# A change to a kernel

A Trainium2 kernel in Tile. Each change is traced through the code before it is run; then its result is given, and at the end why.

## The inputs

From the reference program:

~~~python
kernel_name = 'mk_cond_resid_d2_seqx_r4_e79b26'
~~~

The reference program's inputs, by name, type and shape:

~~~text
x: float32 [2, 1024, 256]
cond_1024: float32 [2, 256]
L0_cond_W_in: float32 [256, 256]
L0_cond_b_in: float32 [256]
L0_cond_Wih0: float32 [768, 256]
L0_cond_Whh0: float32 [768, 256]
L0_cond_bih0: float32 [768]
L0_cond_bhh0: float32 [768]
L0_cond_Wih1: float32 [768, 256]
L0_cond_Whh1: float32 [768, 256]
L0_cond_bih1: float32 [768]
L0_cond_bhh1: float32 [768]
L0_cond_W_out: float32 [256, 256]
L0_cond_b_out: float32 [256]
L0_cond_W_gate: float32 [256, 256]
L0_cond_b_gate: float32 [256]
L1_cond_router_W: float32 [512, 8]
L1_cond_router_bias: float32 [8]
L1_cond_w1: float32 [256, 512]
L1_cond_w3: float32 [256, 512]
L1_cond_w2: float32 [512, 256]
L1_cond_W1e: float32 [8, 256, 256]
L1_cond_W2e: float32 [8, 256, 256]
~~~

## The kernel

This version passes the check below. Parts that the changes do not touch are left out, as marked.

~~~python
from contextlib import ExitStack
import concourse.bass as bass
import concourse.tile as tile
from concourse import mybir
from concourse.masks import make_identity
from concourse._compat import with_exitstack
FP = mybir.dt.float32
BF = mybir.dt.bfloat16
I32 = mybir.dt.int32
F16 = mybir.dt.float16
AF = mybir.ActivationFunctionType
ALU = mybir.AluOpType
AX = mybir.AxisListType
PSUM = bass.MemoryType.PSUM
P = 128
B = 2
T = 1024
D = 256
KD = D // P
N = B * T
HS = 512
KS = HS // P
E = 8
Q = 4
U = D // Q
WIDE = 6 * U + 8
R = P // Q
J = R // B
S = T // J
AHEAD = (64, 44)
TOL = 2.0**-18
TB = 512
MB = 256
NT = N // P
BIG = 3.0e38
NB = 2 * NT + E - 1
IDS = 8
NW = -(-NB // IDS)
EARLY = 2
B_IN, B_OUT, B_GATE, COND, RBIAS = 0, 2, 4, 6, 10
PACKED = 18
@with_exitstack
def gru_moe(ctx, tc, xT, vec, bias, w_in, wih0, whh0, wih1, whh1, w_out, w_gate, router, w1, w3, w2, w1e, w2e, out):
    nc = tc.nc
    const = ctx.enter_context(tc.tile_pool(name="const", bufs=1))
    def weights(src, k, m, name, pool=const):
        t = pool.tile([P, k, m], FP, name=name)
        nc.sync.dma_start(out=t, in_=src.rearrange("(k p) m -> p k m", p=P))
        return t
    def by_sum(ps):
        return ps[:, 0 : 6 * U].rearrange("p (u c) -> p c u", c=6)
    def cols(i):
        return slice(R * i, R * (i + 1))
    vec_sb = const.tile([P, PACKED], FP, name="vec_sb")
    nc.scalar.dma_start(out=vec_sb, in_=vec)
    w_in_sb = weights(w_in, KD, D, "w_in_sb")
    x_sb = const.tile([P, KD, N], FP, name="x_sb")
    xT_v = xT.rearrange("(k p) n -> p k n", p=P)
    def load_x(n0):
        for k in range(KD):
            nc.sync.dma_start(out=x_sb[:, k, n0 : n0 + TB], in_=xT_v[:, k, n0 : n0 + TB])
    load_x(0)
    hs1 = const.tile([P, KD, N], FP, name="h1")
    count = const.tile([P, 1], I32, name="count")
    ones = const.tile([P, 1], FP, name="ones")
    nc.vector.memset(ones, 1.0)
    warm = const.tile([P, 1], FP, name="warm")
    nc.scalar.activation(warm, ones, AF.Sigmoid)
    mix_bias = const.tile([P, KD, B], FP, name="mix_bias")
    for k in range(KD):
        nc.vector.tensor_scalar(
            mix_bias[:, k, :],
            vec_sb[:, COND + k * B : COND + (k + 1) * B],
            vec_sb[:, B_IN + k : B_IN + k + 1],
            None,
            ALU.add,
        )
    class Steps:
        def __init__(self, stack, tag, on_pe, less_z):
            def pool(name, **kw):
                return stack.enter_context(tc.tile_pool(name=name + tag, **kw))
            self.gru_only = gru_only = pool("gru_only", bufs=1)
            self.edge = edge = pool("edge", bufs=1)
            self.step_pool = pool("step", bufs=3)
            self.p_step, self.p_mix = pool("p_step", bufs=1, space=PSUM), pool("p_mix", bufs=2, space=PSUM)
            self.sums, self.rows, self.states, self.starts, self.start_rows = ({} for _ in range(5))
            both = []
            for layer in range(2):
                t = edge.tile([P, 2, 3, U], FP, name=f"both{layer}")
                for q in range(Q):
                    nc.scalar.dma_start(
                        out=t[cols(q)].rearrange("p i g u -> p (i g u)"),
                        in_=bias[layer, q : q + 1, :].to_broadcast([R, 2 * 3 * U]),
                    )
                both.append(t)
            wih0_sb = weights(wih0, KD, 3 * D, "wih0_sb", gru_only)
            whh0_sb = weights(whh0, KD, 3 * D, "whh0_sb", gru_only)
            wih1_sb = weights(wih1, KD, 3 * D, "wih1_sb", gru_only)
            whh1_sb = weights(whh1, KD, 3 * D, "whh1_sb", gru_only)
            self.wih, self.whh = (wih0_sb, wih1_sb), (whh0_sb, whh1_sb)
            if less_z:
                for t, i, engine in (
                    (wih0_sb, 1, nc.vector),
# ... lines 104 to 106 left out
                ):
                    part = t.rearrange("p k (q g u) -> p (k q) g u", q=Q, g=3)[:, :, i, :]
                    engine.tensor_scalar(part, part, -1.0, None, ALU.mult)
            self.picks = gru_only.tile([P, Q, R], BF, name="picks")
            nc.gpsimd.memset(self.picks, 0.0)
            for q in range(Q):
                nc.gpsimd.memset(self.picks[32 * q : 32 * q + 3, q, :], 1.0)
            upto = gru_only.tile([P, 3], FP, name="upto")
# ... lines 115 to 118 left out
            only = gru_only.tile([P, 3], FP, name="only")
            nc.vector.tensor_copy(only, upto)
            nc.vector.tensor_tensor(only[:, 1:3], upto[:, 1:3], upto[:, 0:2], ALU.subtract)
            self.parts, self.sum_bias = {}, []
            for layer in range(2):
                bt = gru_only.tile([P, 4, U], FP, name=f"bt{layer}")
                self.sum_bias.append(bt)
                nc.vector.tensor_copy(bt[:, 0, :], both[layer][:, 1, 2, :])
                nc.vector.tensor_tensor(bt[:, 1:3, :], both[layer][:, 0, 0:2, :], both[layer][:, 1, 0:2, :], ALU.add)
                nc.vector.tensor_copy(bt[:, 3, :], both[layer][:, 0, 2, :])
                if less_z:
                    nc.vector.tensor_scalar(bt[:, 2, :], bt[:, 2, :], -1.0, None, ALU.mult)
                if layer not in on_pe:
                    continue
                part = gru_only.tile([P, 4, U], BF, name=f"part{layer}")
                for i in range(3):
                    rounded = edge.tile([P, 4, U], BF, name=f"rounded{layer}{i}")
                    nc.vector.tensor_copy(rounded, bt)
                    if i < 2:
                        rest = edge.tile([P, 4, U], FP, name=f"rest{layer}{i}")
                        nc.vector.tensor_tensor(rest, bt, rounded, ALU.subtract)
                        bt = rest
                    if i == 0:
                        nc.vector.tensor_scalar(part, rounded, only[:, 0:1], None, ALU.mult)
                    else:
                        nc.vector.scalar_tensor_tensor(part, rounded, only[:, i : i + 1], part, ALU.mult, ALU.add)
                self.parts[layer] = part
            self.mixed_pool = pool("mixed", bufs=2)
        def mix(self, n0):
            mixed = self.mixed_pool.tile([P, KD, MB], FP, name="mixed")
            def piece(m):
                ps = self.p_mix.tile([P, MB], FP, name="ps_mix")
                def products():
                    for k in range(KD):
                        ins = nc.tensor.matmul(
                            out=ps,
                            lhsT=w_in_sb[:, k, m * P : (m + 1) * P],
                            rhs=x_sb[:, k, n0 : n0 + MB],
                            start=(k == 0),
                            stop=(k == KD - 1),
                        )
                        if k == 0:
                            tc.keep_in_program_order(ins)
                def rest():
                    of = ps.rearrange("p (s b j) -> p s b j", b=B, j=J)
                    to = mixed[:, m, :].rearrange("p (s b j) -> p s b j", b=B, j=J)
                    for b in range(B):
                        tc.keep_in_program_order(
                            nc.scalar.activation(
                                to[:, :, b, :], of[:, :, b, :], AF.Tanh, bias=mix_bias[:, m, b : b + 1]
                            )
                        )
                return products, rest
            return mixed, [piece(m) for m in range(KD)]
        def times_input(self, layer, out, given, start):
            for k in range(KD):
                for q in range(Q):
                    ins = nc.tensor.matmul(
                        out=out[cols(q), :, :],
                        lhsT=given(k),
                        rhs=self.wih[layer][:, k, q * 3 * U : (q + 1) * 3 * U].rearrange("p (g u) -> p g u", g=3),
                        start=start and k == 0,
                        stop=start and k == KD - 1,
                        tile_position=(0, 32 * q),
                    )
                    if start and k == 0 and q == 0:
                        tc.keep_in_program_order(ins)
        def begin(self, layer, given):
            ps = self.sums[layer] = self.p_step.tile([P, WIDE], FP, name=f"ps_step{layer}", bufs=2)
            for q in range(Q):
                nc.tensor.matmul(
                    out=by_sum(ps)[cols(q), 0:4, :],
                    lhsT=self.picks[:, q, :],
                    rhs=self.parts[layer],
                    start=True,
                    stop=False,
                    tile_position=(0, 32 * q),
                )
            self.times_input(layer, by_sum(ps)[:, 1:4, :], given, False)
        def add_state(self, layer, given_by_act=False):
            for k in range(KD):
                for q in range(Q):
                    nc.tensor.matmul(
                        out=by_sum(self.sums[layer])[cols(q), 0:3, :],
                        lhsT=self.states[layer][:, k, :],
                        rhs=self.whh[layer][:, k, q * 3 * U : (q + 1) * 3 * U].rearrange("p (g u) -> p g u", g=3),
                        start=False,
                        stop=(k == KD - 1),
                        tile_position=(0, 32 * q),
                        skip_group_check=given_by_act,
                    )
        def finish(self, layer, to):
            ps, h = self.sums[layer], self.rows[layer]
            def new(name, width=U):
                return self.step_pool.tile([P, width], FP, name=f"{name}{layer}")
            a, s, n, zh, zn, row = (new(name) for name in ("a", "s", "n", "zh", "zn", "row"))
            sums = by_sum(ps)
            r, z = new("r"), new("z")
            nc.scalar.activation(r, sums[:, 1, :], AF.Sigmoid)
            nc.scalar.activation(z, sums[:, 2, :], AF.Sigmoid)
            nc.vector.tensor_tensor(a, sums[:, 0, :], r, ALU.mult)
            nc.vector.tensor_tensor(s, a, sums[:, 3, :], ALU.add)
            nc.scalar.activation(n, s, AF.Tanh)
            nc.vector.tensor_tensor(zh, z, h, ALU.mult)
            nc.vector.scalar_tensor_tensor(zn, z, 1.0, n, ALU.subtract, ALU.mult)
            nc.vector.tensor_tensor(row, zh, zn, ALU.subtract)
            nc.vector.transpose(to, row)
            self.rows[layer], self.states[layer] = row, to
        def finish_scanned(self, layer, to, tick):
            ps, h = self.sums[layer], self.rows[layer]
            sums = by_sum(ps)
            gates = self.gates[layer][tick % 2]
            nc.scalar.activation(gates[:, :, :, 1], sums[:, 1:3, :], AF.Sigmoid)
            s = ps[:, 4 : 4 + 6 * U : 3]
            nc.vector.tensor_tensor_scan(
                s,
                gates[:, 0, :, :].rearrange("p u i -> p (u i)"),
                ps[:, 0 : 6 * U : 3],
                0.0,
                ALU.mult,
                ALU.add,
            )
            n = self.n_pool.tile([P, U, 2], FP, name=f"n{layer}")
            nc.scalar.activation(n[:, :, 0], s[:, 1 : 2 * U : 2], AF.Tanh, scale=-1.0)
            tc.keep_in_program_order(
                nc.vector.scalar_tensor_tensor(n[:, :, 1], gates[:, 1, :, 1], 1.0, h, ALU.subtract, ALU.mult)
            )
            row = self.step_pool.tile([P, U, 2], FP, name=f"row{layer}")
            nc.vector.tensor_tensor_scan(
                row.rearrange("p u i -> p (u i)"),
                gates[:, 1, :, :].rearrange("p u i -> p (u i)"),
                n.rearrange("p u i -> p (u i)"),
                0.0,
                ALU.mult,
                ALU.subtract,
            )
            nc.vector.transpose(to, row[:, :, 1])
            self.rows[layer], self.states[layer] = row[:, :, 1], to
    later = {}
    def load_later():
        for name, src, k, m in (
            ("w_gate", w_gate, KD, D),
            ("w_out", w_out, KD, D),
            ("router", router, 2 * KD, E),
            ("w1", w1, KD, HS),
            ("w3", w3, KD, HS),
            ("w2", w2, KS, D),
            ("w1e", w1e, E * KD, D),
            ("w2e", w2e, E * KD, D),
        ):
            later[name] = weights(src, k, m, name + "_sb")
    with ExitStack() as stack:
        g = Steps(stack, "", on_pe=(1,), less_z=True)
        g.gates = [
            [g.gru_only.tile([P, 2, U, 2], FP, name=f"gates{layer}{i}") for i in range(2)] for layer in range(2)
        ]
        for pair in g.gates:
            for t in pair:
                nc.gpsimd.memset(t, 0.0)
        g.n_pool = g.step_pool
        for n0 in range(TB, N, TB):
            load_x(n0)
        load_later()
        edge = g.edge
        h0_pool = stack.enter_context(tc.tile_pool(name="h0", bufs=4))
        p_in = stack.enter_context(tc.tile_pool(name="p_in", bufs=2, space=PSUM))
        zero_state = g.gru_only.tile([P, KD, R], FP, name="zero_state")
        nc.vector.memset(zero_state, 0.0)
        zero_row = g.gru_only.tile([P, U], FP, name="zero_row")
        nc.vector.memset(zero_row, 0.0)
        inputs = g.gru_only.tile([P, S, 4, U], FP, name="inputs")
        nc.vector.tensor_copy(inputs[:, :, 0, :], g.sum_bias[0][:, 0, :].unsqueeze(1).to_broadcast([P, S, U]))
        def input_pair(i):
            ps = p_in.tile([P, 2, 4, U], FP, name="ps_in")
            def piece(j):
                def products():
                    at = (i + j) * R % MB
                    mixed = mixes[(i + j) * R // MB]
                    g.times_input(
                        0, ps[:, j, 1:4, :], lambda k: mixed[:, k, at : at + R], True
                    )
                def rest():
                    if j:
                        tc.keep_in_program_order(
                            nc.vector.tensor_tensor(
                                inputs[:, i : i + 2, 1:4, :],
                                ps[:, :, 1:4, :],
                                g.sum_bias[0][:, 1:4, :].unsqueeze(1).to_broadcast([P, 2, 3, U]),
                                ALU.add,
                            )
                        )
                return products, rest
            return [piece(j) for j in range(2)]
        banks = [g.p_step.tile([P, WIDE], FP, name=f"ps_step0{i}") for i in range(2)]
        zeros = g.gru_only.tile([P, 6 * U], BF, name="zeros")
        nc.vector.memset(zeros, 0.0)
        for bank in banks:
            for q in range(Q):
                nc.tensor.matmul(
                    out=bank[cols(q), 0 : 6 * U],
                    lhsT=zeros[:, 0:R],
                    rhs=zeros,
                    start=True,
                    stop=True,
                    tile_position=(0, 32 * q),
                )
        def given(layer, name, end):
            t = edge.tile([P, KD, R], FP, name=f"{name}{layer}")
            nc.gpsimd.memset(t, 0.0)
            for b in range(B):
                nc.vector.tensor_copy(t[:, :, b * J + 1 : (b + 1) * J], end[:, :, b * J : (b + 1) * J - 1])
            return t
        def turned(state, name):
            t = edge.tile([P, U], FP, name=name)
            nc.vector.transpose(t, state.rearrange("p k r -> p (k r)"))
            return t
        def fit(layer):
            off = edge.tile([P, KD, R], FP, name=f"off{layer}")
            nc.vector.tensor_tensor(off, given(layer, "end", g.states[layer]), g.starts[layer], ALU.subtract)
            off = turned(off, f"off_row{layer}")
            most = edge.tile([P, 2], FP, name=f"most{layer}")
            nc.vector.tensor_reduce(most[:, 0:1], off, AX.X, ALU.max, apply_absolute_value=True)
            nc.vector.tensor_reduce(most[:, 1:2], g.start_rows[layer], AX.X, ALU.max, apply_absolute_value=True)
            t = edge.tile([P, 1], FP, name=f"fit{layer}")
            nc.vector.scalar_tensor_tensor(t, most[:, 1:2], TOL, most[:, 0:1], ALU.mult, ALU.is_ge)
            return t
        def position(layer, tick):
            return tick - AHEAD[0] - layer
        def runs(layer, tick):
            return -AHEAD[layer] <= position(layer, tick) < S
        begun = set()
        def begin_at(layer, tick):
            if not runs(layer, tick) or (layer, tick) in begun:
                return
            begun.add((layer, tick))
            if layer:
                fed = h0[tick - 1]
                g.begin(1, lambda k: fed[:, k, :])
            else:
                g.sums[0] = banks[tick % 2]
                nc.scalar.copy(by_sum(banks[tick % 2])[:, 0:4, :], inputs[:, position(0, tick) % S, :, :])
        fits, h0 = [], {}
        mixes = {}
        def mix_pieces():
            for i, n0 in enumerate(range(0, N, MB)):
                mixes[i], pieces = g.mix(n0)
                yield from pieces
        def input_pieces():
            for i in range(0, S, 2):
                yield from input_pair(i)
        mixing, making = mix_pieces(), input_pieces()
        def take(pieces, n):
            return [p for _, p in zip(range(n), pieces)]
        def work_of(tick):
            alone = AHEAD[0] - AHEAD[1]
            if tick < alone:
                return take(mixing, 2) if tick % 4 == 2 else take(making, 2)
            if tick < alone + 4:
                return take(mixing, 1)
            return take(making, 1)
        def do(pieces, part):
            for piece in pieces:
                piece[part]()
        for piece in take(mixing, 2) + take(making, 4):
            for part in piece:
                part()
        last = None
        for tick in range(AHEAD[0] + S + 1):
            now = [layer for layer in range(2) if runs(layer, tick)]
            for layer in now:
                if layer not in g.states:
                    g.states[layer], g.rows[layer] = zero_state, zero_row
                elif position(layer, tick) == 0:
                    g.starts[layer] = g.states[layer] = given(layer, "start", g.states[layer])
                    g.start_rows[layer] = g.rows[layer] = turned(g.starts[layer], f"start_row{layer}")
            for layer in now:
                begin_at(layer, tick)
                g.add_state(layer, layer == 0)
                work = work_of(tick) if layer == 0 else []
                do(work, 0)
                if last is not None:
                    begin_at(*last)
                if layer:
                    to = hs1[:, :, cols(position(1, tick) % S)]
                else:
                    to = h0[tick] = h0_pool.tile([P, KD, R], FP, name="h0")
                g.finish_scanned(layer, to, tick)
                do(work, 1)
                last = (layer, tick + 1)
                if len(now) == 1:
                    begin_at(*last)
            for layer in now:
                if position(layer, tick) == S - 1:
                    fits.append(fit(layer))
        nc.vector.tensor_tensor(fits[0], fits[0], fits[1], ALU.mult)
        ps = g.p_mix.tile([P, 1], FP, name="ps_fit", tag="ps_mix")
        nc.tensor.matmul(out=ps[0:1, :], lhsT=fits[0], rhs=ones, start=True, stop=True)
        nc.vector.tensor_copy(count[0:1, :], ps[0:1, :])
    gate = const.tile([P, KD, B], FP, name="gate")
    with tc.tile_pool(name="p_gate", bufs=1, space=PSUM) as p_gate:
        ps = p_gate.tile([P, KD, B], FP, name="ps_gate")
        for m in range(KD):
            for k in range(KD):
                nc.tensor.matmul(
                    out=ps[:, m, :],
                    lhsT=later["w_gate"][:, k, m * P : (m + 1) * P],
# ... lines 425 to 428 left out
        for m in range(KD):
            nc.scalar.activation(gate[:, m, :], ps[:, m, :], AF.Sigmoid, bias=vec_sb[:, B_GATE + m : B_GATE + m + 1])
        nc.vector.tensor_scalar(gate, gate, 1.0, None, ALU.add)
    ident = const.tile([P, P], FP, name="ident")
    make_identity(nc, ident)
    cond_b = const.tile([P, KD, P // R, B, J], FP, name="cond_b")
    for k in range(KD):
        for b in range(B):
            i = COND + k * B + b
            nc.vector.tensor_copy(
                cond_b[:, k, :, b, :], vec_sb[:, i : i + 1].unsqueeze(2).to_broadcast([P, P // R, J])
            )
    moe(tc, "", hs1, x_sb, gate, cond_b, ident, vec_sb, later, out)
    n_fit = nc.values_load(count[0:1, 0:1], min_val=0, max_val=P)
    with tc.If(n_fit < P):
        with ExitStack() as stack:
            g = Steps(stack, "_turn", on_pe=(0, 1), less_z=False)
            for n0 in range(0, N, TB):
                load_x(n0)
            all_mixed = g.gru_only.tile([P, KD, N], FP, name="all_mixed")
            for n0 in range(0, N, MB):
                mixed, pieces = g.mix(n0)
                for piece in pieces:
                    for part in piece:
                        part()
                nc.vector.tensor_copy(all_mixed[:, :, n0 : n0 + MB], mixed)
            turn_rows = [g.edge.tile([P, U], FP, name=f"turn_row{layer}") for layer in range(2)]
            turn_states = [g.edge.tile([P, KD, R], FP, name=f"turn_state{layer}") for layer in range(2)]
            column = g.edge.tile([P, KD, R], FP, name="column")
            for t in (*turn_rows, *turn_states, column):
                nc.vector.memset(t, 0.0)
            with tc.For_i(0, T, 1) as t:
                chunk = t >> (S.bit_length() - 1)
                chunk.max_val = J - 1
# ... lines 463 to 466 left out
                for layer in range(2):
                    g.rows[layer], g.states[layer] = turn_rows[layer], turn_states[layer]
                    g.begin(layer, lambda k: (column, turn_states[0])[layer][:, k, :])
                    g.add_state(layer)
                    g.finish(layer, turn_states[layer])
                    nc.vector.tensor_copy(turn_rows[layer], g.rows[layer])
                for b in range(B):
                    for k in range(KD):
                        nc.vector.tensor_copy(hs1[:, k, bass.ds(n + b * J, 1)], turn_states[1][:, k, b : b + 1])
        moe(tc, "_turn", hs1, x_sb, gate, cond_b, ident, vec_sb, later, out)
@with_exitstack
def moe(ctx, tc, tag, h1, x_sb, gate, cond_b, ident, vec_sb, later, out):
# ... lines 479 to 482 left out
    def pool(name, **kw):
        return tc.tile_pool(name=name + tag, **kw)
# ... lines 485 to 487 left out
    route = ctx.enter_context(pool("route", bufs=1))
    rows = ctx.enter_context(pool("rows", bufs=32))
    p_any = ctx.enter_context(pool("p_any", bufs=7, space=PSUM))
    p_few = ctx.enter_context(pool("p_few", bufs=1, space=PSUM))
    x1 = x_sb
    base = post.tile([P, NT, D], FP, name="base")
    given = dram.tile([N, D], FP, name="given")
    back = dram.tile([NB * P, D], FP, name="back")
    more = post.tile([P, KS - KD, N], FP, name="more")
    def hid(m, n):
        return h1[:, m, n] if m < KD else more[:, m - KD, n]
    def bank(name):
        return p_any.tile([P, TB], FP, name=name, tag="bank")
    few = p_few.tile([P, TB], FP, name="few")
# ... lines 502 to 506 left out
    def ramp(name, columns, step, per_partition=0, dtype=FP):
        t = route.tile([P, columns], I32, name=name + "_i")
        nc.gpsimd.iota(t, pattern=[[step, columns]], base=0, channel_multiplier=per_partition)
        f = route.tile([P, columns], dtype, name=name)
        nc.gpsimd.tensor_copy(f, t)
        return f
# ... lines 513 to 516 left out
    before = route.tile([P, P], BF, name="before")
# ... lines 518 to 521 left out
    every = route.tile([P, P], BF, name="every")
    nc.gpsimd.memset(every, 1.0)
    running = route.tile([P, E, NT], FP, name="running")
    nc.gpsimd.memset(running, 1.0)
    nc.gpsimd.memset(running[:, :, 0:1], 0.0)
    adding = route.tile([P, E], FP, name="adding")
    nc.gpsimd.memset(adding, 1.0)
    power = route.tile([P, IDS], FP, name="power")
    for i in range(IDS):
        nc.gpsimd.memset(power[:, i : i + 1], float(8**i))
    owner = route.tile([P, NW, IDS], FP, name="owner")
    nc.gpsimd.memset(owner, 0.0)
    for k in range(KD):
        nc.tensor.matmul(
            out=of_cond,
            lhsT=cond_b[:, k, :, :, :].rearrange("p s b j -> p (s b j)"),
# ... lines 538 to 541 left out
    context = route.tile([P, E], FP, name="context")
    nc.vector.tensor_copy(context, of_cond)
    for blk in range(N // TB):
        n0 = blk * TB
        gated = wk.tile([P, KD, TB], FP, name="gated")
        for k in range(KD):
            nc.vector.tensor_tensor(
                gated[:, k, :].rearrange("p (s b j) -> p s b j", b=B, j=J),
                h1[:, k, n0 : n0 + TB].rearrange("p (s b j) -> p s b j", b=B, j=J),
                gate[:, k, :].unsqueeze(1).unsqueeze(3).to_broadcast([P, TB // R, B, J]),
                ALU.mult,
            )
        for m in range(KD):
            ps = bank("ps_x1")
            for k in range(KD):
                nc.tensor.matmul(
                    out=ps,
                    lhsT=w_out_sb[:, k, m * P : (m + 1) * P],
# ... lines 560 to 563 left out
            nc.vector.scalar_tensor_tensor(
# ... lines 565 to 567 left out
                x_sb[:, m, n0 : n0 + TB],
                ALU.add,
                ALU.add,
            )
        for j in range(n0 // P, (n0 + TB) // P):
            for k in range(KD):
                nc.tensor.matmul(
                    out=logits[:, j, :],
                    lhsT=x1[:, k, j * P : (j + 1) * P],
# ... lines 577 to 580 left out
        for j in range(n0 // P, (n0 + TB) // P, 2):
            ps = bank("ps_tok").rearrange("p (i d) -> p i d", i=2)
            for i in range(2):
                for k in range(KD):
                    nc.tensor.transpose(ps[:, i, k * P : (k + 1) * P], x1[:, k, (j + i) * P : (j + i + 1) * P], ident)
            nc.scalar.copy(base[:, j : j + 2, :], ps)
        nc.sync.dma_start(
            out=given[n0 : n0 + TB, :].rearrange("(j p) d -> p j d", p=P), in_=base[:, n0 // P : (n0 + TB) // P, :]
        )
    def rt(name, *shape, dtype=FP):
        return route.tile([P, *(shape or (NT, E))], dtype, name=name)
    def wide(t):
        return t.to_broadcast([P, NT, E])
    iota = expert.unsqueeze(1).to_broadcast([P, NT, E])
    raw = rt("raw")
    nc.vector.tensor_tensor(raw, logits, context.unsqueeze(1).to_broadcast([P, NT, E]), ALU.add)
    s = rt("s")
    nc.scalar.activation(s, raw, AF.Sigmoid)
    sel = rt("sel")
    nc.vector.tensor_tensor(sel, s, vec_sb[:, RBIAS : RBIAS + E].unsqueeze(1).to_broadcast([P, NT, E]), ALU.add)
    chosen = []
    for i in range(2):
        top = rt(f"top{i}", NT, 1)
        nc.vector.tensor_reduce(top, sel, AX.X, ALU.max)
        at = rt(f"at{i}")
        nc.vector.tensor_tensor(at, sel, wide(top), ALU.is_equal)
        place = rt(f"place{i}")
        nc.vector.scalar_tensor_tensor(place, iota, float(E), at, ALU.subtract, ALU.mult)
        first = rt(f"first{i}", NT, 1)
        nc.vector.tensor_reduce(first, place, AX.X, ALU.min)
        nc.vector.tensor_scalar(first, first, float(E), None, ALU.add)
        one = rt(f"one{i}")
        nc.vector.tensor_tensor(one, iota, wide(first), ALU.is_equal)
        chosen.append(one)
        if i == 0:
            rest = rt("rest")
            nc.vector.scalar_tensor_tensor(rest, one, -BIG, sel, ALU.mult, ALU.add)
            sel = rest
    both = rt("both", dtype=BF)
    nc.vector.tensor_tensor(both, chosen[0], chosen[1], ALU.add)
    for to, which in ((ps_all.rearrange("p (e t) -> p e t", e=E), every), (ps_before, before)):
        nc.tensor.matmul(out=to, lhsT=which, rhs=both.rearrange("p t e -> p e t"), start=True, stop=True)
    upto = rt("upto", E, NT)
    nc.vector.tensor_tensor_scan(
        upto.rearrange("p e t -> p (e t)"), running.rearrange("p e t -> p (e t)"), ps_all, 0.0, ALU.mult, ALU.add
    )
    whole = rt("whole", E, dtype=I32)
    nc.vector.tensor_scalar(whole, upto[:, :, NT - 1], float(P - 1), None, ALU.add)
    nc.vector.tensor_scalar(whole, whole, -P, None, ALU.bitwise_and)
    size = rt("size", E)
    nc.vector.tensor_copy(size, whole)
    end = rt("end", E)
    nc.vector.tensor_tensor_scan(end, adding, size, 0.0, ALU.mult, ALU.add)
    start = rt("start", E)
    nc.vector.tensor_tensor(start, end, size, ALU.subtract)
    slot = rt("slot", E, NT)
    nc.vector.tensor_tensor(slot, upto, ps_all.rearrange("p (e t) -> p e t", e=E), ALU.subtract)
    nc.vector.tensor_tensor(slot, slot, ps_before, ALU.add)
    nc.vector.tensor_tensor(slot, slot, start.unsqueeze(2).to_broadcast([P, E, NT]), ALU.add)
    slot_of = rt("slot_of", 2, NT)
    for c in range(2):
        own = rt(f"own{c}")
        nc.vector.tensor_tensor(own, chosen[c], slot.rearrange("p e t -> p t e"), ALU.mult)
        nc.vector.tensor_reduce(slot_of[:, c, :].unsqueeze(2), own, AX.X, ALU.add)
    slots = rt("slots", 2, NT, dtype=I32)
    nc.vector.tensor_copy(slots, slot_of)
    block = rt("block", 2, NT, dtype=I32)
    nc.vector.tensor_scalar(block, slots, -P, None, ALU.bitwise_and)
    high = rt("high", 2, NT)
    nc.vector.tensor_copy(high, block)
    low = rt("low", 2, NT)
    nc.vector.tensor_tensor(low, slot_of, high, ALU.subtract)
    in_block = rt("in_block", 2, NT, NB, dtype=F16)
    at_lane = rt("at_lane", 2, NT, P, dtype=F16)
    for c in range(2):
        nc.vector.tensor_tensor(
            in_block[:, c, :, :],
            block_start.unsqueeze(1).to_broadcast([P, NT, NB]),
            high[:, c, :].unsqueeze(2).to_broadcast([P, NT, NB]),
            ALU.is_equal,
        )
        nc.vector.tensor_tensor(
            in_block[:, c, :, :],
            in_block[:, c, :, :],
            token.unsqueeze(2).to_broadcast([P, NT, NB]),
            ALU.mult,
        )
        nc.vector.tensor_tensor(
            at_lane[:, c, :, :],
            lane.unsqueeze(1).to_broadcast([P, NT, P]),
            low[:, c, :].unsqueeze(2).to_broadcast([P, NT, P]),
            ALU.is_equal,
        )
    for c in range(2):
        for t in range(NT):
            nc.tensor.matmul(
                out=ps_pick,
                lhsT=at_lane[:, c, t, :],
# ... lines 679 to 719 left out
    def shared_hidden(blk):
        n0 = blk * TB
        for m in range(KS):
# ... lines 723 to 732 left out
            sig = wk.tile([P, TB], FP, name="sig")
            nc.scalar.activation(sig, pa, AF.Sigmoid)
            silu = wk.tile([P, TB], FP, name="silu")
# ... lines 736 to 739 left out
    def turned(of, name):
        ps = bank("ps_" + name)[:, 0:D].rearrange("p (k r) -> p k r", k=KD)
        for k in range(KD):
            nc.tensor.transpose(ps[:, k, :], of[:, k * P : (k + 1) * P], ident)
        t = wk.tile([P, KD, P], FP, name=name, bufs=3)
        nc.vector.tensor_copy(t, ps)
        return t
    def product(of, weights_sb, e, name):
        ps = bank("ps_" + name)[:, 0:D]
        for k in range(KD):
            nc.tensor.matmul(
                out=ps,
                lhsT=of[:, k, :],
                rhs=weights_sb[:, bass.ds(e * KD + k, 1), :],
                start=(k == 0),
                stop=(k == KD - 1),
            )
        return ps
# ... lines 758 to 773 left out
    def fetch(i):
        xg = rows.tile([P, D], FP, name="xg", tag="row")
        nc.gpsimd.indirect_dma_start(
            out=xg,
            out_offset=None,
            in_=given[:, :],
            in_offset=bass.IndirectOffsetOnAxis(ap=pick[:, i : i + 1], axis=0),
        )
        xT[i] = turned(xg, "xT")
    def first(i):
        ps = product(xT.pop(i), w1e_sb, owner_of(i), "h")
        he[i] = wk.tile([P, D], FP, name="he", bufs=3)
        nc.scalar.activation(he[i], ps, AF.Gelu)
    def second(i):
        ps = product(hT.pop(i), w2e_sb, owner_of(i), "y")
        y = wk.tile([P, D], FP, name="y", bufs=3)
        nc.scalar.copy(y, ps)
        nc.sync.dma_start(out=back[i * P : (i + 1) * P, :], in_=y)
    def turn(i):
        hT[i] = turned(he.pop(i), "hT")
    for i in range(-3, NB + 1):
        for do, at in ((first, i + 1), (second, i - 1), (turn, i), (fetch, i + 3)):
# ... lines 796 to 799 left out
    for j in range(NT):
        ps = bank("ps_s")[:, 0:D]
# ... lines 802 to 806 left out
        o = wk.tile([P, D], FP, name="o")
        for c in range(2):
            yb = rows.tile([P, D], FP, name="yb", tag="row")
# ... lines 810 to 819 left out
def kernel(**inputs):
# ... lines 821 to 823 left out
    a = {name: np.asarray(v) for name, v in inputs.items()}
    def cols(v):
        return v.reshape(-1, P).T
    def quarters(v, order=(0, 1, 2)):
        return v.reshape(-1, 3, Q, U)[:, list(order)].swapaxes(1, 2).reshape(-1, 3 * D)
    def states(v):
        return v.reshape(Q, KD, R, -1).swapaxes(0, 1).reshape(D, -1)
    vec = np.concatenate(
# ... lines 832 to 836 left out
    def wih(i):
        return quarters(a[f"L0_cond_Wih{i}"].T)
    def whh(i):
        return states(quarters(a[f"L0_cond_Whh{i}"].T, (2, 0, 1)))
    bias = np.stack(
        [np.concatenate([quarters(a[f"L0_cond_b{n}{i}"]).reshape(Q, 3 * U) for n in ("ih", "hh")], 1) for i in range(2)]
    )
    given = {
        "xT": a["x"].reshape(B, J, S, D).transpose(3, 2, 0, 1).reshape(D, N),
        "vec": vec,
        "bias": bias,
        "w_in": a["L0_cond_W_in"].T,
        "wih0": wih(0),
# ... lines 850 to 863 left out
    for name, v in given.items():
        v = np.ascontiguousarray(v)
        arrays[f"in_{name}"] = v
        args.append(nc.dram_tensor(f"in_{name}", v.shape, mybir.dt.from_np(v.dtype), kind="ExternalInput").ap())
    args.append(nc.dram_tensor("out_dram", (N, D), FP, kind="ExternalOutput").ap())
# ... lines 869 to 873 left out
~~~

## The check

Each version is built for the chip and then run in the instruction-level simulator with its race detector on. The run must end, and the outputs must be finite and agree with the reference within bounds. A version can fail by a data race, a semaphore race, a deadlock, NaN or inf, wrong values, a read of memory that it has not written, or a refusal by the build. The simulator fills memory that was never written with NaN and refuses most reads of bytes that still belong to an earlier tile. Tile gives a tile its slot at its first write; tiles of one tag take their slots in the order in which the code first writes them, while other ready work may be reordered; a deadlock over slots is found when the kernel is built.

## Change 1, to the kernel above

~~~diff
--- before.py
+++ after.py
@@ -28,6 +28,7 @@
 J = R // B
 S = T // J
 AHEAD = (64, 44)
+LAG = 2
 TOL = 2.0**-18
 TB = 512
 MB = 256
@@ -150,39 +151,32 @@
                 ps = self.p_mix.tile([P, MB], FP, name="ps_mix")
                 def products():
                     for k in range(KD):
-                        ins = nc.tensor.matmul(
+                        nc.tensor.matmul(
                             out=ps,
                             lhsT=w_in_sb[:, k, m * P : (m + 1) * P],
                             rhs=x_sb[:, k, n0 : n0 + MB],
                             start=(k == 0),
                             stop=(k == KD - 1),
                         )
-                        if k == 0:
-                            tc.keep_in_program_order(ins)
                 def rest():
                     of = ps.rearrange("p (s b j) -> p s b j", b=B, j=J)
                     to = mixed[:, m, :].rearrange("p (s b j) -> p s b j", b=B, j=J)
                     for b in range(B):
-                        tc.keep_in_program_order(
-                            nc.scalar.activation(
-                                to[:, :, b, :], of[:, :, b, :], AF.Tanh, bias=mix_bias[:, m, b : b + 1]
-                            )
-                        )
+                        nc.scalar.activation(to[:, :, b, :], of[:, :, b, :], AF.Tanh, bias=mix_bias[:, m, b : b + 1])
                 return products, rest
             return mixed, [piece(m) for m in range(KD)]
-        def times_input(self, layer, out, given, start):
+        def times_input(self, layer, out, given, start, given_by_act=False):
             for k in range(KD):
                 for q in range(Q):
-                    ins = nc.tensor.matmul(
+                    nc.tensor.matmul(
                         out=out[cols(q), :, :],
                         lhsT=given(k),
                         rhs=self.wih[layer][:, k, q * 3 * U : (q + 1) * 3 * U].rearrange("p (g u) -> p g u", g=3),
                         start=start and k == 0,
                         stop=start and k == KD - 1,
                         tile_position=(0, 32 * q),
+                        skip_group_check=given_by_act,
                     )
-                    if start and k == 0 and q == 0:
-                        tc.keep_in_program_order(ins)
         def begin(self, layer, given):
             ps = self.sums[layer] = self.p_step.tile([P, WIDE], FP, name=f"ps_step{layer}", bufs=2)
             for q in range(Q):
@@ -224,7 +218,7 @@
             nc.vector.tensor_tensor(row, zh, zn, ALU.subtract)
             nc.vector.transpose(to, row)
             self.rows[layer], self.states[layer] = row, to
-        def finish_scanned(self, layer, to, tick):
+        def finish_scanned(self, layer, to, tick, after_n, between):
             ps, h = self.sums[layer], self.rows[layer]
             sums = by_sum(ps)
             gates = self.gates[layer][tick % 2]
@@ -238,11 +232,11 @@
                 ALU.mult,
                 ALU.add,
             )
-            n = self.n_pool.tile([P, U, 2], FP, name=f"n{layer}")
+            n = self.step_pool.tile([P, U, 2], FP, name=f"n{layer}")
             nc.scalar.activation(n[:, :, 0], s[:, 1 : 2 * U : 2], AF.Tanh, scale=-1.0)
-            tc.keep_in_program_order(
-                nc.vector.scalar_tensor_tensor(n[:, :, 1], gates[:, 1, :, 1], 1.0, h, ALU.subtract, ALU.mult)
-            )
+            after_n()
+            nc.vector.scalar_tensor_tensor(n[:, :, 1], gates[:, 1, :, 1], 1.0, h, ALU.subtract, ALU.mult)
+            between()
             row = self.step_pool.tile([P, U, 2], FP, name=f"row{layer}")
             nc.vector.tensor_tensor_scan(
                 row.rearrange("p u i -> p (u i)"),
@@ -268,14 +262,13 @@
         ):
             later[name] = weights(src, k, m, name + "_sb")
     with ExitStack() as stack:
-        g = Steps(stack, "", on_pe=(1,), less_z=True)
+        g = Steps(stack, "", on_pe=(), less_z=True)
         g.gates = [
             [g.gru_only.tile([P, 2, U, 2], FP, name=f"gates{layer}{i}") for i in range(2)] for layer in range(2)
         ]
         for pair in g.gates:
             for t in pair:
                 nc.gpsimd.memset(t, 0.0)
-        g.n_pool = g.step_pool
         for n0 in range(TB, N, TB):
             load_x(n0)
         load_later()
@@ -288,31 +281,19 @@
         nc.vector.memset(zero_row, 0.0)
         inputs = g.gru_only.tile([P, S, 4, U], FP, name="inputs")
         nc.vector.tensor_copy(inputs[:, :, 0, :], g.sum_bias[0][:, 0, :].unsqueeze(1).to_broadcast([P, S, U]))
-        def input_pair(i):
-            ps = p_in.tile([P, 2, 4, U], FP, name="ps_in")
-            def piece(j):
-                def products():
-                    at = (i + j) * R % MB
-                    mixed = mixes[(i + j) * R // MB]
-                    g.times_input(
-                        0, ps[:, j, 1:4, :], lambda k: mixed[:, k, at : at + R], True
-                    )
-                def rest():
-                    if j:
-                        tc.keep_in_program_order(
-                            nc.vector.tensor_tensor(
-                                inputs[:, i : i + 2, 1:4, :],
-                                ps[:, :, 1:4, :],
-                                g.sum_bias[0][:, 1:4, :].unsqueeze(1).to_broadcast([P, 2, 3, U]),
-                                ALU.add,
-                            )
-                        )
-                return products, rest
-            return [piece(j) for j in range(2)]
-        banks = [g.p_step.tile([P, WIDE], FP, name=f"ps_step0{i}") for i in range(2)]
+        def input_piece(i):
+            ps = p_in.tile([P, 3, U], FP, name="ps_in")
+            def products():
+                at = i * R % MB
+                mixed = mixes[i * R // MB]
+                g.times_input(0, ps, lambda k: mixed[:, k, at : at + R], True)
+            def rest():
+                nc.vector.tensor_tensor(inputs[:, i, 1:4, :], ps, g.sum_bias[0][:, 1:4, :], ALU.add)
+            return products, rest
+        banks = [[g.p_step.tile([P, WIDE], FP, name=f"ps_step{layer}{i}") for i in range(2)] for layer in range(2)]
         zeros = g.gru_only.tile([P, 6 * U], BF, name="zeros")
         nc.vector.memset(zeros, 0.0)
-        for bank in banks:
+        for bank in banks[0] + banks[1]:
             for q in range(Q):
                 nc.tensor.matmul(
                     out=bank[cols(q), 0 : 6 * U],
@@ -343,20 +324,19 @@
             nc.vector.scalar_tensor_tensor(t, most[:, 1:2], TOL, most[:, 0:1], ALU.mult, ALU.is_ge)
             return t
         def position(layer, tick):
-            return tick - AHEAD[0] - layer
+            return tick - AHEAD[0] - LAG * layer
         def runs(layer, tick):
             return -AHEAD[layer] <= position(layer, tick) < S
-        begun = set()
-        def begin_at(layer, tick):
-            if not runs(layer, tick) or (layer, tick) in begun:
-                return
-            begun.add((layer, tick))
-            if layer:
-                fed = h0[tick - 1]
-                g.begin(1, lambda k: fed[:, k, :])
-            else:
-                g.sums[0] = banks[tick % 2]
-                nc.scalar.copy(by_sum(banks[tick % 2])[:, 0:4, :], inputs[:, position(0, tick) % S, :, :])
+        def prepare(layer, tick):
+            if runs(layer, tick):
+                nc.scalar.copy(
+                    by_sum(banks[layer][tick % 2])[:, 0:4, :],
+                    g.sum_bias[1] if layer else inputs[:, position(0, tick) % S, :, :],
+                )
+        def feed(tick):
+            if runs(1, tick):
+                fed = h0[tick - LAG]
+                g.times_input(1, by_sum(banks[1][tick % 2])[:, 1:4, :], lambda k: fed[:, k, :], False, True)
         fits, h0 = [], {}
         mixes = {}
         def mix_pieces():
@@ -364,13 +344,13 @@
                 mixes[i], pieces = g.mix(n0)
                 yield from pieces
         def input_pieces():
-            for i in range(0, S, 2):
-                yield from input_pair(i)
+            for i in range(S):
+                yield input_piece(i)
         mixing, making = mix_pieces(), input_pieces()
         def take(pieces, n):
             return [p for _, p in zip(range(n), pieces)]
         def work_of(tick):
-            alone = AHEAD[0] - AHEAD[1]
+            alone = AHEAD[0] - AHEAD[1] + LAG
             if tick < alone:
                 return take(mixing, 2) if tick % 4 == 2 else take(making, 2)
             if tick < alone + 4:
@@ -382,34 +362,34 @@
         for piece in take(mixing, 2) + take(making, 4):
             for part in piece:
                 part()
-        last = None
-        for tick in range(AHEAD[0] + S + 1):
-            now = [layer for layer in range(2) if runs(layer, tick)]
-            for layer in now:
-                if layer not in g.states:
-                    g.states[layer], g.rows[layer] = zero_state, zero_row
-                elif position(layer, tick) == 0:
-                    g.starts[layer] = g.states[layer] = given(layer, "start", g.states[layer])
-                    g.start_rows[layer] = g.rows[layer] = turned(g.starts[layer], f"start_row{layer}")
-            for layer in now:
-                begin_at(layer, tick)
-                g.add_state(layer, layer == 0)
-                work = work_of(tick) if layer == 0 else []
-                do(work, 0)
-                if last is not None:
-                    begin_at(*last)
-                if layer:
-                    to = hs1[:, :, cols(position(1, tick) % S)]
-                else:
-                    to = h0[tick] = h0_pool.tile([P, KD, R], FP, name="h0")
-                g.finish_scanned(layer, to, tick)
-                do(work, 1)
-                last = (layer, tick + 1)
-                if len(now) == 1:
-                    begin_at(*last)
-            for layer in now:
-                if position(layer, tick) == S - 1:
-                    fits.append(fit(layer))
+        prepare(0, 0)
+        with tc.manual_schedule():
+            for tick in range(AHEAD[0] + S + LAG):
+                now = [layer for layer in range(2) if runs(layer, tick)]
+                for layer in now:
+                    if layer not in g.states:
+                        g.states[layer], g.rows[layer] = zero_state, zero_row
+                    elif position(layer, tick) == 0:
+                        g.starts[layer] = g.states[layer] = given(layer, "start", g.states[layer])
+                        g.start_rows[layer] = g.rows[layer] = turned(g.starts[layer], f"start_row{layer}")
+                work = work_of(tick)
+                for layer in now:
+                    g.sums[layer] = banks[layer][tick % 2]
+                    g.add_state(layer, True)
+                    if layer == 0:
+                        do(work, 0)
+                        to = h0[tick] = h0_pool.tile([P, KD, R], FP, name="h0")
+                        g.finish_scanned(0, to, tick, lambda: prepare(0, tick + 1), lambda: do(work, 1))
+                    else:
+                        feed(tick + 1)
+                        to = hs1[:, :, cols(position(1, tick) % S)]
+                        g.finish_scanned(1, to, tick, lambda: prepare(1, tick + LAG), lambda: None)
+                if 1 not in now:
+                    prepare(1, tick + LAG)
+                    feed(tick + 1)
+                for layer in now:
+                    if position(layer, tick) == S - 1:
+                        fits.append(fit(layer))
         nc.vector.tensor_tensor(fits[0], fits[0], fits[1], ALU.mult)
         ps = g.p_mix.tile([P, 1], FP, name="ps_fit", tag="ps_mix")
         nc.tensor.matmul(out=ps[0:1, :], lhsT=fits[0], rhs=ones, start=True, stop=True)
~~~

### Trace

1. The diff, hunk by hunk.
   - `LAG = 2` is added.
   - `mix` and `times_input` lose `tc.keep_in_program_order`; `times_input` gains `given_by_act`.
   - `finish_scanned` gains the callbacks `after_n` and `between`; `n` moves from `n_pool` to `step_pool`, which was the same pool.
   - `on_pe=()` removes the PE bias parts of the main pass.
   - `input_pair` becomes `input_piece`, with `ps_in` at `[P, 3, U]`.
   - `banks` becomes two fixed PSUM tiles per layer, all zeroed by matmuls.
   - `position` uses `LAG * layer`; `begin_at` becomes `prepare` (ACT copy) and `feed` (PE products).
   - `alone` grows by LAG.
   - The tick loop moves under `tc.manual_schedule()`.

2. PSUM space. WIDE = 392 fp32 = 1568 bytes, one bank. `p_step` holds ps_step00, 01, 10 and 11: 4 banks. `p_mix` has 2 and `p_in` 2 (768 bytes each, padded to a bank). The sum is 8 of 8. The old count was 2 single tiles plus ps_step1 with bufs=2, also 4. It fits.

3. Does accumulation onto ACT-written data work for layer 1? The Trainium skill's PSUM page says ACT writes leave the has_written bits alone, and a matmul without the first flag adds where the bit is set. `for bank in banks[0] + banks[1]` runs `start=True` over columns 0:384 on all four quadrants, so all the bits are set. Later products into those banks use start=False; `times_input(1, ..., False, True)` gives `start and k == 0` = False. The mix and input matmuls with start=True go to other banks. The seed is therefore added to.

4. Layer 1, first trips. Layer 1 runs when tick-66 >= -44, so from tick 22.
   - At tick 20 `prepare(1, 22)` writes banks[1][0] with `sum_bias[1]`, [P,4,U], matching `by_sum(...)[:, 0:4, :]`.
   - At tick 21 `prepare(1, 23)` writes banks[1][1], then `feed(22)` adds h0[20].
   - At tick 22 `add_state` uses zero_state, `feed(23)` adds h0[21] to the prepared banks[1][1], and `prepare(1, 24)` writes banks[1][0].

   Does that last copy overwrite sums still in use? It is traced after the sigmoid, the scan and the tanh that read that bank; `row` then uses only SBUF. Tile's dependency tracking orders the copy after those readers. The question closes.

5. Layer 0 and the end. `prepare(0, 0)` precedes the loop; each tick prepares the other parity bank. At tick 64 the start states are built, and tick 65 feeds h0[64] for layer 1 position 0 at tick 66. The last tick is 64+64+2-1 = 129, giving position 63 for layer 1. `h0_pool` has 4 slots, and h0[tick] is last needed by `feed` at tick+1, apart from the readers at the pass boundary. `fits` receives layer 0 at tick 127 and layer 1 at 129. Indices and values agree.

6. The work order against `mixed`, `bufs=2`. One chunk is MB/R = 256/32 = 8 input pieces; there are 8 chunks. Chunk c takes the slot of chunk c-2, released only when pieces 8(c-2) to 8(c-2)+7 have read it. The preamble does chunk 0 and pieces 0-3.
   - Ticks 0, 1: pieces 4-7. Tick 2: chunk 1. Ticks 3-5: 8-13.
   - Tick 6: chunk 2, over chunk 0 (0-7 done). Ticks 7-9: 14-19.
   - Tick 10: chunk 3, over chunk 1 (8-15 done). Ticks 11-13: 20-25.
   - Tick 14: chunk 4, over chunk 2 (16-23 done). Ticks 15-17: 26-31.
   - Tick 18: chunk 5, over chunk 3 (24-31 done, exactly). Ticks 19-21: 32-37.
   - Tick 22 = alone: `take(mixing, 1)`, chunk 6, over chunk 4, which pieces 32-39 read. Pieces 38 and 39 have not been issued; ticks 22-25 all take mixing, so 38 comes at tick 26 and 39 at tick 27.

7. Can ACT get past tick 22? In `do(work, 1)`, passed as `between`, the Tanh writes `mixed` of chunk 6, its first write, so it needs the slot of chunk 4. That waits for PE's piece 39 at tick 27. Behind it on ACT, in written order, stand layer 1's sigmoid of tick 22 and layer 0's sigmoid of tick 23. Without the latter no gates, no row and no h0[23] appear, so PE cannot do tick 24's `add_state`, which precedes pieces 38 and 39 on its queue. The skill's PSUM page calls the ScalarE queue strict FIFO, and TensorE's matmuls start in program order. The cycle is: ACT chunk 6, PE piece 39, PE `add_state` at tick 24, DVE row at tick 23, ACT sigmoid at tick 23, ACT chunk 6.

8. The count also disagrees with the passing version: there alone = 20, pieces 0-33 are done and chunk 6 comes at tick 20, over chunk 4 as well. What resolves it? That loop was left to Tile's scheduler, which may move ready work: of the `mixed` chunks, pieces 34-39 need only chunk 4, so they can go ahead of the blocked chunk 6. This requires that `keep_in_program_order` not fix the order of chunk 7's first product before piece 34 absolutely; its text is not printed, but the version passes. The new loop stands under `tc.manual_schedule()`, whose name says that the written order is the schedule. Then nothing moves pieces 38 and 39 forward. Its exact meaning is also not printed, which is the remaining doubt.

9. Other places. `input_piece` writes three gates by DVE into `inputs[:, i, 1:4, :]`; gate 0 was filled before. Piece i is ready before `prepare` reads it: at tick 21 pieces through 37 exist while index 22 is wanted. DVE reads one PSUM operand there. The `_turn` pass still has on_pe=(0, 1), so `begin` finds its parts. Lines left out of `__init__` do not decide this.

10. Weighing. Accumulation, banks, lag indices and the final tick hold. The fault met first is the slot cycle at tick 22, certain if the manual schedule keeps the written order, and it would be found while the kernel is built. The forecast is a deadlock over the `mixed` slots; a pass would need the scheduler to move pieces 38 and 39 forward all the same.

Verdict before the run: it deadlocks (chance of passing: 24 in 100).

### Result

The version deadlocked.

~~~text
DeadlockException: Deadlock detected!
Tile mixed_1066 (needed by I-1086, InstActivation from kernel.py::165) is waiting for a slot of tag 'mixed' (without tag= or offset=, a tile's tag is its name) of pool 'mixed' (bufs=2); all of that tag's slots are held by mixed_770, mixed_913.
If the tiles on a line above must be live at the same time, raise bufs= for their tag or give some of them another tag.
  line 849, in kernel: with tile.TileContext(nc) as tc:
~~~

## Trying a fix

Steps 6 and 7 found this: `mixed_1066` is chunk 6, `mixed_770` and `mixed_913` are chunks 4 and 5. Chunk 7 repeats the slip, needing pieces 40 to 47 first. Both belong after their last readers, in `work_of`; that costs no SBUF, unlike raising `bufs=2`.

~~~diff
--- before.py
+++ after.py
@@ -354,5 +354,5 @@
             if tick < alone:
                 return take(mixing, 2) if tick % 4 == 2 else take(making, 2)
-            if tick < alone + 4:
+            if tick - alone in (2, 3, 12, 13):
                 return take(mixing, 1)
             return take(making, 1)
~~~

Ticks 22 and 23 make pieces 38 and 39, ticks 24 and 25 mix chunk 6, ticks 26 to 33 make 40 to 47, ticks 34 and 35 mix chunk 7, and ticks 36 to 51 make 48 to 63. Every piece precedes its `prepare`, and no tile grows. The remaining risk is a second fault in the manual schedule or in layer 1's seeded banks, which the build stop hid; the traced orders there hold, so a pass is likely. Chance of passing: 84 in 100.

The patched version passed the check.

The pass confirms that the reordered work ends the cycle and that the forecast's second faults did not appear; the patched version was not run on a chip. The patch cures the fault and keeps the manual schedule and the lag of 2. It gives up mixing chunks 6 and 7 in four ticks in a row. The offsets 2, 3, 12 and 13 are counted for this order of pieces and have to be recounted when `AHEAD`, `LAG` or `MB` changes. `pool("mixed", bufs=2)` is another place, but one more slot is not enough there: with three, chunk 7 takes the slot of chunk 4 at tick 24 and still waits for piece 39. By the count of step 6 the old order needs four slots; this was not run.

## Why change 1 failed

The stated check says that a tile takes its slot at its first write. In a fixed order a wait for that slot also blocks everything written behind it on the same queue. With two slots, the last reader of the older chunk must therefore not depend, through its own queue or another, on anything behind that write; writing the reader before the write ensures this. `take(mixing, 1)` also stands in the original kernel, but outside `tc.manual_schedule()`; that movable ready work protected it there is likely, as the definition is not printed.

On a chip. The build stops while the instructions are being ordered, so no program exists and nothing reaches a chip.

The trace in hindsight. The forecast was right, and by the real cause. Steps 6 and 7 decided it, and their count and cycle hold. The bank sum of 8, the lag indices and the last tick 129 of steps 2 and 5 hold too.

Step 8 rested on a guess about `tc.manual_schedule()` and `keep_in_program_order`, whose definitions are not printed, and said so. The first result shows that pieces 38 and 39 were not moved ahead. The pass of the patched version, which changes only the order of the work, bears this out. How far `keep_in_program_order` binds in the original kernel stays open. No second fault was named, and none showed.

To carry over. When a loop moves under a manual schedule, recount for every rotating tile tag whether the last reader of the old slot is written before the first write of the tile that takes it. Where it is not, follow each queue from there to see whether that reader waits for anything behind the write.
